# Chunked selective-scan block followed by a top-two mixture-of-experts layer

A Trainium2 kernel in raw Bass, and a series of changes to it. Each change is traced through the code, then its result is given.

The kernel normalises x, projects it in chunks, applies a four-tap convolution and runs 64 scan steps, one for each of 4 groups and 16 states. It then projects back, routes tokens to the best two of 16 experts and evaluates all experts with combine weights that are zero where an expert is not chosen. The tensor engine spreads the B and C rows over the partitions with the selector matrix sel, the Scalar engine writes the decays into PSUM, gpsimd forms the products in the three-slot ring u, and the Vector engine scans and weighs. The last 16 scan steps, which belong to the second half of the batch, are interleaved with the expert matmuls of the first half. All buffers have fixed addresses, and counted semaphores such as u_r, Bs_r, scan_r and xsh_r order the engines.

## The inputs

The reference program's inputs, by name, type and shape:

~~~text
x: float32 [4, 128, 16, 16]
L0_conv_norm_g: float32 [128]
L0_conv_norm_b: float32 [128]
L0_conv_in_proj_w: float32 [128, 32]
L0_conv_conv_w: float32 [64, 4]
L0_conv_conv_b: float32 [64]
L0_conv_x_proj_w: float32 [34, 64]
L0_conv_dt_proj_w: float32 [64, 2]
L0_conv_dt_proj_b: float32 [64]
L0_conv_A_log: float32 [64, 16]
L0_conv_D_param: float32 [64]
L0_conv_out_proj_w: float32 [32, 64]
L0_conv_proj_w: float32 [128, 128]
L0_conv_proj_b: float32 [128]
L0_conv_skip_scale: float32 [1]
L0_ffn_router_w: float32 [16, 128]
L0_ffn_gate_w: float32 [16, 128, 256]
L0_ffn_up_w: float32 [16, 128, 256]
L0_ffn_down_w: float32 [16, 256, 128]
~~~

## The kernel

This version passes the check below.

~~~python
from contextlib import ExitStack
import numpy as np
import concourse.bass as bass
from concourse import mybir
P = 128
BATCH, C, T = 4, 128, 256
CHUNKS, DM, DI = 4, 32, 64
PAIRS = CHUNKS // 2
NS = 16
RANK = 2
TAPS = 4
E, F = 16, 256
FH = F // P
HALVES = 2
N = BATCH * T // HALVES
GROUPS = HALVES * PAIRS
DTK = 2 * RANK + 1
LN2 = float(np.log(2.0))
LOG1P = (2.00000001, 0.66666317, 0.40024839, 0.27961494, 0.28174741)
BLK = N // P
EPS_IN, EPS = 1e-6, 1e-5
WCH = 2
CHUNKS_W = 2 * E // WCH
SCAN0, SCAN1 = 0, PAIRS * NS
STEPS = GROUPS * NS
POOL0 = 3 * NS
POOL_SLOTS = 20
FRONT_W = 8
PIECES = 9
F32, F32R, U32 = mybir.dt.float32, mybir.dt.float32r, mybir.dt.uint32
ALU, ACT = mybir.AluOpType, mybir.ActivationFunctionType
COLS = {}
_at = 0
for _name, _width in (("norm_g", 1), ("norm_b", 1), ("proj_b", 1), ("skip", 1), ("conv_w", TAPS), ("conv_b", 1),
                      ("D", 1), ("A_log", NS), ("in_x", P), ("in_z", P), ("bc", P), ("dt_in", 2 * RANK),
                      ("dt_out", P), ("out", 2 * DM), ("proj", P), ("router", E)):
    COLS[_name] = (_at, _at + _width)
    _at += _width
NPACK = _at
def build(nc, x, params, gate_w, up_w, down_w, out):
    with ExitStack() as ctx:
        def sb(name, shape, dt=F32):
            return ctx.enter_context(nc.sbuf_tensor(name, shape, dt))
        bank = [ctx.enter_context(nc.psum_tensor(f"bank{i}", [P, N], F32)) for i in range(8)]
        DECAY = (0, 1)
        STATE_SUM = (7, 6, 7)
        BACK = ((4, 5, 6), (0, 1, 2))
        YSUM, SPREAD = 6, 7
        B_BANK = 2
        def c_bank(k):
            return 3 + k % 3 if k < SCAN1 else 3
        def c_before(k):
            return max((j + 1 for j in range(k) if c_bank(j) == c_bank(k)), default=0)
        def gate_bank(k, f):
            return 0 if k >= E and f else 4
        def up_bank(k, f):
            return 1 if k >= E and f else 5
        X = sb("X", [P, HALVES, N])
        par = sb("par", [P, NPACK])
        W_hi = [sb("Wg_hi", [P, E, F], F32R), sb("Wu_hi", [P, E, F], F32R)]
        W_lo = [sb("Wg_lo", [P, E, F], F32R), sb("Wu_lo", [P, E, F], F32R)]
        Wd = sb("Wd", [P, E, FH, C])
        mean_w = sb("mean_w", [P, P])
        var_in_w = sb("var_in_w", [P, P])
        cst = sb("cst", [P, 4])
        ident = sb("ident", [P, P])
        iota_e = sb("iota_e", [P, BLK, E])
        sel = sb("sel", [P, NS, P], F32R)
        sel_e = sb("sel_e", [P // 2, E], F32R)
        unit = sb("unit", [P, 32])
        A = sb("A", [P, NS])
        xm = sb("xm", [P, HALVES, N])
        sq = sb("sq", [P, HALVES, N])
        chk = sb("chk", [P, HALVES, N])
        xc = sb("xc", [P, GROUPS, N])
        zs = sb("zs", [P, GROUPS, N])
        dt = sb("dt", [P, GROUPS, N])
        dtx = sb("dtx", [P, GROUPS, N])
        BC = sb("BC", [P, GROUPS, N], F32R)
        y = sb("y", [P, GROUPS, N])
        ring = sb("ring", [P, 3 + 2 + 2 + 3, N])
        u, Bs, h, hc = ring[:, 0:3], ring[:, 3:5], ring[:, 5:7], ring[:, 7:10]
        L = sb("L", [P, BLK, E])
        top = sb("top", [P, BLK, 8])
        topi = sb("topi", [P, BLK, 8], U32)
        topf = sb("topf", [P, BLK, 2])
        w01 = sb("w01", [P, BLK, 2])
        e1 = sb("e1", [P, BLK, 1])
        oh = sb("oh", [P, 2, BLK, E])
        cpad = sb("cpad", [P, BLK, P // 2])
        CE = sb("CE", [P // 2, HALVES, N], F32R)
        tn_hi = sb("tn_hi", [P, HALVES, N], F32R)
        tn_lo = sb("tn_lo", [P, HALVES, N], F32R)
        xs_hi = sb("xs_hi", [P, 2, N], F32R)
        xs_lo = sb("xs_lo", [P, 2, N], F32R)
        xs = xc[:, 0, :]
        th = dt[:, 0:FH]
        hid = (y[:, 0:FH], zs[:, 0:FH])
        tn = xm
        dtr = ring[0:DTK, 5:5 + GROUPS]
        lr = ring[:, 0:GROUPS]
        lw = dtx
        stage = (sq[:, 0], sq[:, 1])
        eps_in, eps, zero, mln2 = (cst[:, i:i + 1] for i in range(4))
        def p(name):
            a, b = COLS[name]
            return par[:, a:b]
        names = ("x_in0 x_in1 par_in wd_in const0 const1 ident_r sel0 sel1 sel_r sele_r A_r cen_r sq_r mean_r var_r ln_r "
                 "rstd_r norm_r chk_r xi_r z_r conv_r xc_r zs_r bc_r dtraw_r dtr_r dtp_r bch_r bcl_r abs_r lz_r lw_r "
                 "lq_r lp_r dt_r dtx_r pB pC Bs_r dA_r u_r scan_r hc_r red_r acc_r yg_r y_r op_r y2_r y3_r "
                 "pj_r x1_r tn_r tnh_r tnl_r lg_r L_r top_r topi_r topf_r dif_r ex_r sum_r w0_r w1_r eq_r ow_r ce_r "
                 "tr_r ceh_r cel_r ceb_r xs_r xsh_r xsl_r g_r up_r th_r m_r hid_r yd_r res_r out_d "
                 "w_hi w_lo").split() + [f"w_in{c}" for c in range(CHUNKS_W)]
        S = {n: ctx.enter_context(nc.semaphore(n)) for n in names}
        def acc_count(k):
            return sum(1 for i in range(POOL0, k) if i % NS)
        def beside(slot):
            steps = [i for i in range(POOL_SLOTS) if i % 5 != 4]
            if slot in steps:
                return POOL0 + steps.index(slot)
            return STEPS if slot == POOL_SLOTS else None
        def back_pieces(e):
            first = POOL_SLOTS // FH + 1
            i, room = e - first, E - first
            return range(PIECES * i // room, PIECES * (i + 1) // room) if i >= 0 else ()
        block = ctx.enter_context(nc.Block())
        @block.sync
        def _(sp):
            for hb in range(HALVES):
                sp.dma_start(X[:, hb, :].rearrange("p (b t) -> p b t", t=T),
                             x[2 * hb:2 * hb + 2].rearrange("b c t -> c b t")).then_inc(S[f"x_in{hb}"], 16)
            for c in range(CHUNKS_W):
                if c >= 2:
                    sp.wait_ge(S["w_lo"], c - 1)
                else:
                    sp.wait_ge(S["norm_r"], c + 1)
                src = (gate_w, up_w)[c * WCH // E][c * WCH % E:c * WCH % E + WCH]
                sp.dma_start(stage[c % 2].rearrange("p (e f) -> p e f", f=F), src.rearrange("e h f -> h e f"))\
                    .then_inc(S[f"w_in{c}"], 16)
                if c == 3:
                    sp.dma_start(Wd[:], down_w.rearrange("e (f p) h -> p e f h", p=P)).then_inc(S["wd_in"], 16)
            for hb in range(HALVES):
                sp.wait_ge(S["res_r"], hb + 1)
                sp.dma_start(out[2 * hb:2 * hb + 2].rearrange("b c t -> c b t"),
                             X[:, hb, :].rearrange("p (b t) -> p b t", t=T)).then_inc(S["out_d"], 16)
            sp.wait_ge(S["out_d"], 16 * HALVES)
        @block.gpsimd
        def _(pool):
            g = nc.gpsimd
            g.memset(mean_w[:], 1.0 / C).then_inc(S["const0"], 1)
            g.memset(var_in_w[:], (1.0 + EPS) / C).then_inc(S["const0"], 1)
            for i, value in enumerate((EPS_IN * EPS, EPS, 0.0, -LN2)):
                g.memset(cst[:, i:i + 1], value).then_inc(S["const0"], 1)
            g.memset(unit[:], 0.0).then_inc(S["sel0"], 1)
            pool.wait_ge(S["sel0"], 1)
            for q in range(4):
                v = unit[32 * q:32 * q + 32, :]
                g.affine_select(out=v, in_=v, compare_op=ALU.not_equal, fill=1.0, base=0,
                                pattern=[[-1, 32]], channel_multiplier=1).then_inc(S["sel1"], 1)
            pool.wait_ge(S["sel1"], 4)
            g.memset(dtr, 1.0).then_inc(S["const1"], 1)
            g.memset(cpad[:], 0.0).then_inc(S["const1"], 1)
            g.iota(iota_e[:], pattern=[[0, BLK], [1, E]], base=0, channel_multiplier=0,
                   allow_small_or_imprecise_dtypes=True).then_inc(S["const1"], 1)
            g.memset(ident[:], 0.0).then_inc(S["sel0"], 1)
            pool.wait_ge(S["sel0"], 2)
            g.affine_select(out=ident[:], in_=ident[:], compare_op=ALU.not_equal, fill=1.0, base=0,
                            pattern=[[-1, P]], channel_multiplier=1).then_inc(S["ident_r"], 1)
            def split_rest(c):
                pool.wait_ge(S["w_hi"], c + 1)
                w, es = c * WCH // E, slice(c * WCH % E, c * WCH % E + WCH)
                g.tensor_tensor(W_lo[w][:, es], stage[c % 2].rearrange("p (e f) -> p e f", f=F),
                                W_hi[w][:, es].bitcast(F32), ALU.subtract).then_inc(S["w_lo"], 1)
            for c in range(FRONT_W):
                split_rest(c)
            for gr in range(GROUPS):
                pool.wait_ge(S["dt_r"], gr + 1)
                g.tensor_tensor(dtx[:, gr, :], dt[:, gr, :], xc[:, gr, :], ALU.mult).then_inc(S["dtx_r"], 1)
            def scan_input(k):
                pool.wait_ge(S["Bs_r"], k + 1)
                if k >= 3:
                    pool.wait_ge(S["scan_r"], 2 * (k - 2))
                g.tensor_tensor(u[:, k % 3], dtx[:, k // NS, :], Bs[:, k % 2], ALU.mult).then_inc(S["u_r"], 1)
            def add_state(k):
                if k > POOL0:
                    pool.wait_ge(S["hc_r"], k + 1)
                    pool.wait_ge(S["acc_r"], acc_count(k))
                    g.tensor_tensor(y[:, k // NS, :], y[:, k // NS, :], hc[:, k % 3], ALU.add).then_inc(S["acc_r"], 1)
            def split_scaled(k):
                pool.wait_ge(S["xsh_r"], k + 1)
                if k >= 2:
                    pool.wait_ge(S["up_r"], FH * (k - 1))
                g.tensor_tensor(xs_lo[:, k % 2, :], xs, xs_hi[:, k % 2, :].bitcast(F32), ALU.subtract)\
                    .then_inc(S["xsl_r"], 1)
            pool.wait_ge(S["dtx_r"], GROUPS)
            for k in range(SCAN0, POOL0):
                scan_input(k)
                if k >= 4 and k % 2 == 0 and FRONT_W + k // 2 - 2 < CHUNKS_W:
                    split_rest(FRONT_W + k // 2 - 2)
            scan_input(POOL0)
            split_scaled(0)
            for slot in range(FH * E):
                k = beside(slot)
                if k is not None:
                    if k + 1 < STEPS:
                        scan_input(k + 1)
                    add_state(k - 1)
                if slot % FH == 0 and slot // FH + 1 < E:
                    split_scaled(slot // FH + 1)
            for e in range(E):
                split_scaled(E + e)
        @block.scalar
        def _(act):
            a = nc.scalar
            act.dma_start(par[:], params).then_inc(S["par_in"], 16)
            a.preload_act_table_set("natural_log_exp_and_others")
            act.wait_ge(S["par_in"], 16)
            act.wait_ge(S["const0"], 6)
            a.activation(A[:], p("A_log"), ACT.Exp, bias=zero).then_inc(S["A_r"], 1)
            def square(hb, n):
                act.wait_ge(S["cen_r"], n + 1)
                a.activation(sq[:, hb, :], xm[:, hb, :], ACT.Square, bias=zero).then_inc(S["sq_r"], 1)
            def inverse_std(hb, n, b, bias):
                act.wait_ge(S["var_r"], n + 1)
                a.activation(sq[:, hb, :], bank[b][:], ACT.Ln, bias=bias).then_inc(S["ln_r"], 1)
                act.wait_ge(S["ln_r"], n + 1)
                a.activation(sq[:, hb, :], sq[:, hb, :], ACT.Exp, scale=-0.5, bias=zero).then_inc(S["rstd_r"], 1)
            def round_weights(c):
                act.wait_ge(S[f"w_in{c}"], 16)
                w, es = c * WCH // E, slice(c * WCH % E, c * WCH % E + WCH)
                a.activation(W_hi[w][:, es], stage[c % 2].rearrange("p (e f) -> p e f", f=F), ACT.Copy)\
                    .then_inc(S["w_hi"], 1)
            for hb in range(HALVES):
                square(hb, hb)
            for hb in range(HALVES):
                inverse_std(hb, hb, 2 + hb, eps_in)
            a.preload_act_table_set("silu_and_others")
            for gr in range(GROUPS):
                act.wait_ge(S["z_r"], gr + 1)
                a.activation(zs[:, gr, :], bank[gr][:], ACT.Silu, bias=zero).then_inc(S["zs_r"], 1)
            for gr in range(GROUPS):
                act.wait_ge(S["conv_r"], TAPS * GROUPS - GROUPS + gr + 1)
                a.activation(xc[:, gr, :], y[:, gr, :], ACT.Silu, bias=p("conv_b")).then_inc(S["xc_r"], 1)
            a.preload_act_table_set("sigmoid_and_others")
            act.wait_ge(S["const1"], 3)
            for gr in range(GROUPS):
                act.wait_ge(S["dtraw_r"], gr + 1)
                a.activation(dtr[0:2 * RANK, gr, :], bank[gr][0:2 * RANK, :], ACT.Copy).then_inc(S["dtr_r"], 1)
                act.wait_ge(S["bc_r"], gr + 1)
                a.activation(BC[:, gr, :], bank[4 + gr][:], ACT.Copy).then_inc(S["bch_r"], 1)
            for gr in range(GROUPS):
                for c in range(gr * FRONT_W // GROUPS, (gr + 1) * FRONT_W // GROUPS):
                    round_weights(c)
                act.wait_ge(S["dtp_r"], gr + 1)
                a.activation(dt[:, gr, :], bank[gr][:], ACT.Abs, bias=zero).then_inc(S["abs_r"], 1)
                act.wait_ge(S["abs_r"], gr + 1)
                a.activation(dt[:, gr, :], dt[:, gr, :], ACT.Sigmoid, scale=-1.0, bias=mln2).then_inc(S["lz_r"], 1)
                act.wait_ge(S["lz_r"], gr + 1)
                a.activation(lw[:, gr, :], dt[:, gr, :], ACT.Square, bias=zero).then_inc(S["lw_r"], 1)
            a.preload_act_table_set("natural_log_exp_and_others")
            def copy_b(k):
                act.wait_ge(S["pB"], k + 1)
                if k >= 2:
                    act.wait_ge(S["u_r"], k - 1)
                a.activation(Bs[:, k % 2], bank[B_BANK][:], ACT.Copy).then_inc(S["Bs_r"], 1)
            def decay(k):
                if k >= 2:
                    act.wait_ge(S["scan_r"], 2 * (k - 1))
                s = k % NS
                a.activation(bank[DECAY[k % 2]][:], dt[:, k // NS, :], ACT.Exp, scale=A[:, s:s + 1], bias=zero)\
                    .then_inc(S["dA_r"], 1)
            def scan_step(k):
                if k + 3 < STEPS:
                    copy_b(k + 3)
                if k + 2 < STEPS:
                    decay(k + 2)
            act.wait_ge(S["A_r"], 2)
            act.wait_ge(S["dt_r"], GROUPS)
            for k in range(3):
                copy_b(k)
            for k in range(2):
                decay(k)
            for k in range(SCAN0, SCAN1):
                scan_step(k)
                if k % 2 and FRONT_W + k // 2 < CHUNKS_W:
                    round_weights(FRONT_W + k // 2)
            def back(hb, i):
                bk = BACK[hb]
                if i == 2:
                    square(hb, HALVES + 2 * hb)
                if i in (3, 6):
                    a.preload_act_table_set("natural_log_exp_and_others")
                if i == 3:
                    inverse_std(hb, HALVES + 2 * hb, bk[2], eps)
                if i == 5:
                    square(hb, HALVES + 2 * hb + 1)
                if i == 6:
                    inverse_std(hb, HALVES + 2 * hb + 1, bk[2], eps)
                    act.wait_ge(S["tn_r"], hb + 1)
                    a.activation(tn_hi[:, hb, :], tn[:, hb, :], ACT.Copy).then_inc(S["tnh_r"], 1)
                if i == 7:
                    act.wait_ge(S["dif_r"], hb + 1)
                    a.activation(e1[:], e1[:], ACT.Exp, bias=zero).then_inc(S["ex_r"], 1)
                if i == 8:
                    act.wait_ge(S["tr_r"], BLK * (hb + 1))
                    a.activation(CE[:, hb, :], bank[bk[1]][0:64, :], ACT.Copy).then_inc(S["ceh_r"], 1)
            def round_scaled(k):
                act.wait_ge(S["xs_r"], k + 1)
                if k >= 2:
                    act.wait_ge(S["up_r"], FH * (k - 1))
                a.activation(xs_hi[:, k % 2, :], xs, ACT.Copy).then_inc(S["xsh_r"], 1)
            def gate_tanh(k, f):
                act.wait_ge(S["g_r"], FH * k + f + 1)
                if k:
                    act.wait_ge(S["hid_r"], FH * (k - 1) + f + 1)
                a.activation(th[:, f, :], bank[gate_bank(k, f)][:], ACT.Tanh, scale=0.5, bias=zero).then_inc(S["th_r"], 1)
            for k in range(SCAN1, POOL0):
                scan_step(k)
                if k % 2:
                    back(0, (k - SCAN1) // 2)
            back(0, PIECES - 1)
            a.preload_act_table_set("exp_and_others")
            round_scaled(0)
            for k in range(HALVES * E):
                for f in range(FH):
                    gate_tanh(k, f)
                    j = beside(FH * k + f)
                    if j is not None and j < STEPS:
                        scan_step(j)
                    if f == 0 and k + 1 < HALVES * E and k != E - 1:
                        round_scaled(k + 1)
                if k < E:
                    for i in back_pieces(k):
                        back(1, i)
                if k == E - 1:
                    round_scaled(E)
        @block.vector
        def _(dve):
            v = nc.vector
            def centre(hb, n, b, src):
                dve.wait_ge(S["mean_r"], n + 1)
                v.tensor_tensor(xm[:, hb, :], src, bank[b][:], ALU.subtract).then_inc(S["cen_r"], 1)
            def scale(hb, n, name="norm_r"):
                dve.wait_ge(S["rstd_r"], n + 1)
                v.tensor_tensor(xm[:, hb, :], xm[:, hb, :], sq[:, hb, :], ALU.mult).then_inc(S[name], 1)
            for hb in range(HALVES):
                centre(hb, hb, hb, X[:, hb, :])
            dve.wait_ge(S["sel1"], 4)
            v.tensor_copy(sel[:].rearrange("r s (j d) -> r s j d", j=2),
                          unit[:].rearrange("r (j s o) -> r s j o", j=2, o=1).broadcast_to([P, NS, 2, DI]))\
                .then_inc(S["sel_r"], 1)
            v.tensor_scalar(sel_e[:], unit[0:64, 0:E], 0.5, None, ALU.mult).then_inc(S["sele_r"], 1)
            dve.wait_ge(S["A_r"], 1)
            v.tensor_scalar(A[:], A[:], -1.0, None, ALU.mult).then_inc(S["A_r"], 1)
            for hb in range(HALVES):
                scale(hb, hb)
            dve.wait_ge(S["par_in"], 16)
            for hb in range(HALVES):
                dve.wait_ge(S["norm_r"], hb + 1)
                v.tensor_scalar(chk[:, hb, :], xm[:, hb, :], p("norm_g"), p("norm_b"), ALU.mult, ALU.add)\
                    .then_inc(S["chk_r"], 1)
            cw = COLS["conv_w"][0]
            for tap in range(TAPS):
                for gr in range(GROUPS):
                    w = par[:, cw + TAPS - 1 - tap:cw + TAPS - tap]
                    src = bank[4 + gr][:].rearrange("p (b t) -> p b t", t=T)[:, :, 0:T - tap]
                    dst = y[:, gr, :].rearrange("p (b t) -> p b t", t=T)[:, :, tap:T]
                    if tap == 0:
                        dve.wait_ge(S["xi_r"], gr + 1)
                        v.tensor_scalar(dst, src, w, None, ALU.mult).then_inc(S["conv_r"], 1)
                    else:
                        dve.wait_ge(S["conv_r"], (tap - 1) * GROUPS + gr + 1)
                        v.scalar_tensor_tensor(dst, src, w, dst, ALU.mult, ALU.add).then_inc(S["conv_r"], 1)
            for gr in range(GROUPS):
                dve.wait_ge(S["bch_r"], gr + 1)
                for r in (slice(32, 64), slice(96, 128)):
                    v.tensor_tensor(BC[r, gr, :], bank[4 + gr][r, :], BC[r, gr, :].bitcast(F32), ALU.subtract)\
                        .then_inc(S["bcl_r"], 1)
            for gr in range(GROUPS):
                dve.wait_ge(S["lw_r"], gr + 1)
                v.tensor_scalar(lr[:, gr, :], lw[:, gr, :], LOG1P[4], LOG1P[3], ALU.mult, ALU.add).then_inc(S["lq_r"], 1)
            for i in (None, 2, 1):
                for gr in range(GROUPS):
                    dve.wait_ge(S["lq_r"], (0 if i is None else 3 - i) * GROUPS + gr + 1)
                    v.scalar_tensor_tensor(lr[:, gr, :], lr[:, gr, :], 0.0 if i is None else LOG1P[i], lw[:, gr, :],
                                           ALU.add, ALU.mult).then_inc(S["lq_r"], 1)
            for gr in range(GROUPS):
                dve.wait_ge(S["lq_r"], 3 * GROUPS + gr + 1)
                v.scalar_tensor_tensor(lr[:, gr, :], lr[:, gr, :], LOG1P[0], dt[:, gr, :], ALU.add, ALU.mult)\
                    .then_inc(S["lp_r"], 1)
            for gr in range(GROUPS):
                dve.wait_ge(S["lp_r"], gr + 1)
                v.scalar_tensor_tensor(dt[:, gr, :], bank[gr][:], 0.0, lr[:, gr, :], ALU.max, ALU.add)\
                    .then_inc(S["dt_r"], 1)
            def scan(k):
                dve.wait_ge(S["dA_r"], k + 1)
                dve.wait_ge(S["u_r"], k + 1)
                if k >= 2:
                    dve.wait_ge(S["hc_r"], k - 1)
                for b in range(2):
                    t = slice(b * T, (b + 1) * T)
                    v.tensor_tensor_scan(h[:, k % 2, t], bank[DECAY[k % 2]][:, t], u[:, k % 3, t], 0.0,
                                         ALU.mult, ALU.add).then_inc(S["scan_r"], 1)
            def weigh(k):
                dve.wait_ge(S["pC"], k + 1)
                dve.wait_ge(S["scan_r"], 2 * (k + 1))
                if k >= 3:
                    dve.wait_ge(S["red_r"], min(k - 2, POOL0))
                if k - 3 > POOL0:
                    dve.wait_ge(S["acc_r"], acc_count(k - 2))
                dst = y[:, k // NS, :] if k == POOL0 else hc[:, k % 3]
                v.tensor_tensor(dst, h[:, k % 2], bank[c_bank(k)][:], ALU.mult).then_inc(S["hc_r"], 1)
            def finish_group(gr):
                if gr < GROUPS - 1:
                    dve.wait_ge(S["red_r"], NS * (gr + 1))
                    total = bank[STATE_SUM[gr]][:]
                else:
                    dve.wait_ge(S["acc_r"], acc_count(STEPS))
                    total = y[:, gr, :]
                v.scalar_tensor_tensor(y[:, gr, :], xc[:, gr, :], p("D"), total, ALU.mult, ALU.add)\
                    .then_inc(S["yg_r"], 1)
                dve.wait_ge(S["yg_r"], gr + 1)
                v.tensor_tensor(y[:, gr, :], y[:, gr, :], zs[:, gr, :], ALU.mult).then_inc(S["y_r"], 1)
            def back(hb, i):
                bk = BACK[hb]
                if i == 0:
                    finish_group(PAIRS * hb + 1)
                if i == 1:
                    dve.wait_ge(S["op_r"], hb + 1)
                    v.scalar_tensor_tensor(chk[:, hb, :], chk[:, hb, :], p("skip"), bank[bk[0]][:], ALU.mult, ALU.add)\
                        .then_inc(S["y2_r"], 1)
                if i == 2:
                    centre(hb, HALVES + 2 * hb, bk[1], chk[:, hb, :])
                if i == 3:
                    scale(hb, HALVES + 2 * hb)
                    dve.wait_ge(S["norm_r"], HALVES + hb + 1)
                    v.tensor_scalar(chk[:, hb, :], xm[:, hb, :], p("norm_g"), p("norm_b"), ALU.mult, ALU.add)\
                        .then_inc(S["y3_r"], 1)
                if i == 4:
                    dve.wait_ge(S["pj_r"], hb + 1)
                    v.scalar_tensor_tensor(X[:, hb, :], bank[bk[0]][:], p("proj_b"), X[:, hb, :], ALU.add, ALU.add)\
                        .then_inc(S["x1_r"], 1)
                if i == 5:
                    centre(hb, HALVES + 2 * hb + 1, bk[1], X[:, hb, :])
                if i == 6:
                    scale(hb, HALVES + 2 * hb + 1, "tn_r")
                    dve.wait_ge(S["tnh_r"], hb + 1)
                    v.tensor_tensor(tn_lo[:, hb, :], tn[:, hb, :], tn_hi[:, hb, :].bitcast(F32), ALU.subtract)\
                        .then_inc(S["tnl_r"], 1)
                if i == 7:
                    dve.wait_ge(S["lg_r"], hb + 1)
                    v.tensor_copy(L[:].rearrange("p b e -> p (b e)"), bank[bk[0]][:, 0:BLK * E]).then_inc(S["L_r"], 1)
                    dve.wait_ge(S["L_r"], hb + 1)
                    for b in range(BLK):
                        v.max(top[:, b, :], L[:, b, :]).then_inc(S["top_r"], 1)
                    for b in range(BLK):
                        dve.wait_ge(S["top_r"], BLK * hb + b + 1)
                        v.max_index(topi[:, b, :], top[:, b, :], L[:, b, :]).then_inc(S["topi_r"], 1)
                    v.tensor_tensor(e1[:], top[:, :, 1:2], top[:, :, 0:1], ALU.subtract).then_inc(S["dif_r"], 1)
                    dve.wait_ge(S["topi_r"], BLK * (hb + 1))
                    v.tensor_copy(topf[:], topi[:, :, 0:2]).then_inc(S["topf_r"], 1)
                if i == 8:
                    dve.wait_ge(S["topf_r"], hb + 1)
                    for j in range(2):
                        v.tensor_tensor(oh[:, j], iota_e[:], topf[:, :, j:j + 1].broadcast_to([P, BLK, E]),
                                        ALU.is_equal).then_inc(S["eq_r"], 1)
                    dve.wait_ge(S["ex_r"], hb + 1)
                    v.tensor_scalar(w01[:, :, 0:1], e1[:], 1.0, None, ALU.add).then_inc(S["sum_r"], 1)
                    dve.wait_ge(S["sum_r"], hb + 1)
                    v.reciprocal(w01[:, :, 0:1], w01[:, :, 0:1]).then_inc(S["w0_r"], 1)
                    dve.wait_ge(S["w0_r"], hb + 1)
                    v.tensor_tensor(w01[:, :, 1:2], e1[:], w01[:, :, 0:1], ALU.mult).then_inc(S["w1_r"], 1)
                    dve.wait_ge(S["w1_r"], hb + 1)
                    for j in range(2):
                        dve.wait_ge(S["eq_r"], 2 * hb + j + 1)
                        v.tensor_tensor(oh[:, j], oh[:, j], w01[:, :, j:j + 1].broadcast_to([P, BLK, E]), ALU.mult)\
                            .then_inc(S["ow_r"], 1)
                    dve.wait_ge(S["ow_r"], 2 * hb + 2)
                    for part in range(2):
                        v.tensor_tensor(cpad[:, :, 32 * part:32 * part + E], oh[:, 0], oh[:, 1], ALU.add)\
                            .then_inc(S["ce_r"], 1)
                    dve.wait_ge(S["ceh_r"], hb + 1)
                    v.tensor_tensor(CE[32:64, hb, :], bank[bk[1]][32:64, :], CE[32:64, hb, :].bitcast(F32),
                                    ALU.subtract).then_inc(S["cel_r"], 1)
            def scale_tokens(k):
                dve.wait_ge(S["ceb_r"], k + 1)
                if k:
                    dve.wait_ge(S["xsl_r"], k)
                v.tensor_tensor(xs, tn[:, k // E, :], bank[SPREAD][:], ALU.mult).then_inc(S["xs_r"], 1)
            def gate(k, f):
                dve.wait_ge(S["th_r"], FH * k + f + 1)
                v.scalar_tensor_tensor(th[:, f, :], th[:, f, :], 1.0, bank[gate_bank(k, f)][:], ALU.add, ALU.mult)\
                    .then_inc(S["m_r"], 1)
            def hidden(k, f):
                dve.wait_ge(S["up_r"], FH * k + f + 1)
                dve.wait_ge(S["m_r"], FH * k + f + 1)
                if k >= 2:
                    dve.wait_ge(S["yd_r"], FH * (k - 2) + f + 1)
                v.tensor_tensor(hid[k % 2][:, f, :], th[:, f, :], bank[up_bank(k, f)][:], ALU.mult).then_inc(S["hid_r"], 1)
            for k in range(SCAN0, SCAN1):
                scan(k)
                if k:
                    weigh(k - 1)
                if k == NS + 3:
                    finish_group(0)
            for k in range(SCAN1, POOL0):
                scan(k)
                weigh(k - 1)
                if k % 2:
                    back(0, (k - SCAN1) // 2)
            weigh(POOL0 - 1)
            back(0, PIECES - 1)
            finish_group(2)
            scale_tokens(0)
            for k in range(HALVES * E):
                for f in range(FH):
                    gate(k, f)
                    j = beside(FH * k + f)
                    if j is not None and j < STEPS:
                        scan(j)
                    hidden(k, f)
                    if j is not None and j > POOL0:
                        weigh(j - 1)
                    if f == 0 and k + 1 < HALVES * E and k != E - 1:
                        scale_tokens(k + 1)
                if k < E:
                    for i in back_pieces(k):
                        back(1, i)
                if k % E == E - 1:
                    if k == E - 1:
                        scale_tokens(E)
                    hb = k // E
                    dve.wait_ge(S["yd_r"], (k + 1) * FH)
                    v.tensor_tensor(X[:, hb, :], X[:, hb, :], bank[YSUM][:], ALU.add).then_inc(S["res_r"], 1)
        @block.tensor
        def _(pe):
            t = nc.tensor
            pe.wait_ge(S["const0"], 2)
            def mm(o, w, r, name, start=True, stop=True):
                return t.matmul(o, w, r, start=start, stop=stop).then_inc(S[name], 1)
            def mean(b, src):
                mm(bank[b][:], mean_w[:], src, "mean_r")
            def variance(hb, n, b, w):
                pe.wait_ge(S["sq_r"], n + 1)
                mm(bank[b][:], w[:], sq[:, hb, :], "var_r")
            for hb in range(HALVES):
                pe.wait_ge(S[f"x_in{hb}"], 16)
                mean(hb, X[:, hb, :])
            for hb in range(HALVES):
                variance(hb, hb, 2 + hb, var_in_w)
            pe.wait_ge(S["par_in"], 16)
            for hb in range(HALVES):
                pe.wait_ge(S["chk_r"], hb + 1)
                for q in range(PAIRS):
                    rows = slice(64 * q, 64 * q + 64)
                    mm(bank[4 + 2 * hb + q][:], p("in_x")[rows], chk[rows, hb, :], "xi_r")
            pe.wait_ge(S["cen_r"], HALVES)
            pe.wait_ge(S["ln_r"], HALVES)
            for hb in range(HALVES):
                for q in range(PAIRS):
                    rows = slice(64 * q, 64 * q + 64)
                    mm(bank[2 * hb + q][:], p("in_z")[rows], chk[rows, hb, :], "z_r")
            for gr in range(GROUPS):
                pe.wait_ge(S["xc_r"], gr + 1)
                pe.wait_ge(S["zs_r"], gr + 1)
                mm(bank[gr][0:2 * RANK, :], p("dt_in"), xc[:, gr, :], "dtraw_r")
                mm(bank[4 + gr][:], p("bc"), xc[:, gr, :], "bc_r")
            for gr in range(GROUPS):
                pe.wait_ge(S["dtr_r"], gr + 1)
                mm(bank[gr][:], p("dt_out")[0:DTK], dtr[:, gr, :], "dtp_r")
            pe.wait_ge(S["sel_r"], 1)
            pe.wait_ge(S["ident_r"], 1)
            pe.wait_ge(S["bcl_r"], 2 * GROUPS)
            pe.wait_ge(S["dt_r"], GROUPS)
            def sum_state(k):
                gr, s = divmod(k, NS)
                if k == 2 * NS:
                    pe.wait_ge(S["yg_r"], 2)
                elif s == 0 and gr:
                    pe.wait_ge(S["hc_r"], k)
                pe.wait_ge(S["hc_r"], k + 1)
                mm(bank[STATE_SUM[gr]][:], ident[:], hc[:, k % 3], "red_r", s == 0, s == NS - 1)
            def spread_b(k):
                if k:
                    pe.wait_ge(S["Bs_r"], k)
                mm(bank[B_BANK][:], sel[0:64, k % NS, :], BC[0:64, k // NS, :], "pB")
            def spread_c(k):
                if c_before(k):
                    pe.wait_ge(S["hc_r"], c_before(k))
                mm(bank[c_bank(k)][:], sel[64:128, k % NS, :], BC[64:128, k // NS, :], "pC")
            for k in range(3):
                spread_b(k)
            for k in range(2):
                spread_c(k)
            for k in range(SCAN0, SCAN1):
                spread_b(k + 3)
                if k + 2 < SCAN1:
                    spread_c(k + 2)
                if k >= 2:
                    sum_state(k - 2)
            def back(hb, i):
                bk = BACK[hb]
                if i == 1:
                    for q in range(PAIRS):
                        pe.wait_ge(S["y_r"], 2 * hb + q + 1)
                        o = t.matmul(bank[bk[0]][64 * q:64 * q + 64, :], p("out"), y[:, 2 * hb + q, :],
                                     start=True, stop=True)
                    o.then_inc(S["op_r"], 1)
                if i == 2:
                    pe.wait_ge(S["y2_r"], hb + 1)
                    mean(bk[1], chk[:, hb, :])
                if i == 3:
                    variance(hb, HALVES + 2 * hb, bk[2], mean_w)
                if i == 4:
                    pe.wait_ge(S["y3_r"], hb + 1)
                    mm(bank[bk[0]][:], p("proj"), chk[:, hb, :], "pj_r")
                if i == 5:
                    pe.wait_ge(S["x1_r"], hb + 1)
                    mean(bk[1], X[:, hb, :])
                if i == 6:
                    variance(hb, HALVES + 2 * hb + 1, bk[2], mean_w)
                if i == 7:
                    pe.wait_ge(S["tn_r"], hb + 1)
                    for b in range(BLK):
                        o = t.matmul(bank[bk[0]][:, b * E:(b + 1) * E], tn[:, hb, b * P:(b + 1) * P], p("router"),
                                     start=True, stop=True)
                    o.then_inc(S["lg_r"], 1)
                if i == 8:
                    pe.wait_ge(S["ce_r"], 2 * (hb + 1))
                    for b in range(BLK):
                        t.transpose(bank[bk[1]][0:64, b * P:(b + 1) * P], cpad[:, b, :], ident[:])\
                            .then_inc(S["tr_r"], 1)
            def spread_gate(k):
                pe.wait_ge(S["cel_r"], k // E + 1)
                if k:
                    pe.wait_ge(S["xs_r"], k)
                mm(bank[SPREAD][:], sel_e[:, k % E:k % E + 1].broadcast_to([P // 2, P]), CE[:, k // E, :], "ceb_r")
            def product(b, w, k, f, hi, lo, name):
                ws = slice(f * P, (f + 1) * P)
                t.matmul(bank[b][:], W_hi[w][:, k % E, ws], hi, start=True, stop=False)
                t.matmul(bank[b][:], W_hi[w][:, k % E, ws], lo, start=False, stop=False)
                mm(bank[b][:], W_lo[w][:, k % E, ws], hi, name, False, True)
            def down(k, f):
                pe.wait_ge(S["hid_r"], FH * k + f + 1)
                e = k % E
                if e == 0 and f == 0 and k:
                    pe.wait_ge(S["res_r"], k // E)
                mm(bank[YSUM][:], Wd[:, e, f, :], hid[k % 2][:, f, :], "yd_r",
                   e == 0 and f == 0, e == E - 1 and f == FH - 1)
            for k in range(SCAN1, POOL0):
                spread_b(k + 3)
                sum_state(k - 2)
                spread_c(k)
                if k % 2:
                    back(0, (k - SCAN1) // 2)
            sum_state(POOL0 - 2)
            sum_state(POOL0 - 1)
            back(0, PIECES - 1)
            pe.wait_ge(S["sele_r"], 1)
            pe.wait_ge(S["wd_in"], 16)
            pe.wait_ge(S["w_lo"], CHUNKS_W)
            pe.wait_ge(S["yg_r"], 3)
            spread_gate(0)
            for k in range(HALVES * E):
                hb = k // E
                if k == E:
                    pe.wait_ge(S["cel_r"], HALVES)
                for f in range(FH):
                    slot = FH * k + f
                    if f == 0:
                        pe.wait_ge(S["tnl_r"], hb + 1)
                    if slot:
                        pe.wait_ge(S["m_r"], slot if gate_bank(k, f) == gate_bank((slot - 1) // FH, 1 - f) else slot - 1)
                    product(gate_bank(k, f), 0, k, f, tn_hi[:, hb, :], tn_lo[:, hb, :], "g_r")
                    j = beside(slot)
                    if j is not None:
                        if j + 3 < STEPS:
                            spread_b(j + 3)
                        if j > POOL0:
                            spread_c(j - 1)
                    if f == 0:
                        pe.wait_ge(S["xsl_r"], k + 1)
                    if slot:
                        pe.wait_ge(S["hid_r"], slot if up_bank(k, f) == up_bank((slot - 1) // FH, 1 - f) else slot - 1)
                    product(up_bank(k, f), 1, k, f, xs_hi[:, k % 2, :], xs_lo[:, k % 2, :], "up_r")
                    if f == 0 and k + 1 < HALVES * E and k != E - 1:
                        spread_gate(k + 1)
                    if k % E:
                        down(k - 1, f)
                if k < E:
                    for i in back_pieces(k):
                        back(1, i)
                if k % E == E - 1:
                    if k == E - 1:
                        spread_gate(E)
                    for f in range(FH):
                        down(k, f)
def kernel(**inputs):
    import concourse.bacc as bacc
    from concourse.bass_utils import run_bass_kernel_spmd as run
    a = {k.removeprefix("L0_"): np.asarray(v) for k, v in inputs.items()}
    par = np.zeros((P, NPACK), np.float32)
    def put(name, m, row=0, col=0):
        c0 = COLS[name][0] + col
        par[row:row + m.shape[0], c0:c0 + m.shape[1]] = m
    put("norm_g", a["conv_norm_g"][:, None])
    put("norm_b", a["conv_norm_b"][:, None])
    put("proj_b", a["conv_proj_b"][:, None])
    put("skip", np.broadcast_to(a["conv_skip_scale"][:, None], (P, 1)))
    put("proj", a["conv_proj_w"].T)
    put("router", a["ffn_router_w"].T)
    for j in range(2):
        for name, key in (("conv_b", "conv_conv_b"), ("D", "conv_D_param")):
            put(name, a[key][:, None], DI * j)
        put("conv_w", a["conv_conv_w"], DI * j)
        put("A_log", a["conv_A_log"], DI * j)
        put("dt_in", a["conv_x_proj_w"].T[:, 0:RANK], DI * j, RANK * j)
        put("dt_out", a["conv_dt_proj_w"].T, RANK * j, DI * j)
        put("dt_out", a["conv_dt_proj_b"][None, :], 2 * RANK, DI * j)
        put("out", a["conv_out_proj_w"].T, DI * j, DM * j)
        for part in range(2):
            for i in range(2):
                put("bc", a["conv_x_proj_w"].T[:, RANK + NS * i:RANK + NS * (i + 1)], DI * j, 64 * i + 32 * part + NS * j)
    for q in range(CHUNKS):
        put("in_x", a["conv_in_proj_w"].T[:, 0:DI], DM * q, DI * (q % 2))
        put("in_z", a["conv_in_proj_w"].T[:, DI:2 * DI], DM * q, DI * (q % 2))
    arrays = {"x": np.ascontiguousarray(a["x"].reshape(BATCH, C, T)), "params": par, "gate_w": a["ffn_gate_w"],
              "up_w": a["ffn_up_w"], "down_w": a["ffn_down_w"]}
    nc = bacc.Bacc("TRN2", target_bir_lowering=False, num_devices=1)
    args = [nc.dram_tensor(k, v.shape, F32, kind="ExternalInput").ap() for k, v in arrays.items()]
    out = nc.dram_tensor("out", (BATCH, C, T), F32, kind="ExternalOutput").ap()
    build(nc, *args, out)
    r = run(nc, [arrays], core_ids=[0])
    return r.results[0]["out"].reshape(BATCH, C, 16, 16)
~~~

## The check

Each version is built for the chip and then run in the instruction-level simulator with its race detector on. The run must end, and the outputs must be finite and agree with the reference within bounds. A version can fail by a data race (a PSUM bank conflict among them), a semaphore race, a deadlock, NaN or inf, wrong values, a read of memory that it has not written, or a refusal by the build. The simulator fills memory that was never written with NaN and refuses most reads of bytes that still belong to an earlier tile.

## Change 1, to the kernel above

~~~diff
--- before.py
+++ after.py
@@ -66,8 +66,7 @@
         ident = sb("ident", [P, P])
         iota_e = sb("iota_e", [P, BLK, E])
         sel = sb("sel", [P, NS, P], F32R)
-        sel_e = sb("sel_e", [P // 2, E], F32R)
-        unit = sb("unit", [P, 32])
+        sel_e = sb("sel_e", [P // 2, E, P], F32R)
         A = sb("A", [P, NS])
         xm = sb("xm", [P, HALVES, N])
         sq = sb("sq", [P, HALVES, N])
@@ -100,6 +99,8 @@
         dtr = ring[0:DTK, 5:5 + GROUPS]
         lr = ring[:, 0:GROUPS]
         lw = dtx
+        sel_tmp = y[:].rearrange("p g n -> p (g n)")
+        sel_e_tmp = dt[0:64].rearrange("p g n -> p (g n)")
         stage = (sq[:, 0], sq[:, 1])
         eps_in, eps, zero, mln2 = (cst[:, i:i + 1] for i in range(4))
         def p(name):
@@ -151,12 +152,12 @@
             g.memset(var_in_w[:], (1.0 + EPS) / C).then_inc(S["const0"], 1)
             for i, value in enumerate((EPS_IN * EPS, EPS, 0.0, -LN2)):
                 g.memset(cst[:, i:i + 1], value).then_inc(S["const0"], 1)
-            g.memset(unit[:], 0.0).then_inc(S["sel0"], 1)
+            g.memset(sel_tmp, 0.0).then_inc(S["sel0"], 1)
             pool.wait_ge(S["sel0"], 1)
             for q in range(4):
-                v = unit[32 * q:32 * q + 32, :]
+                v = sel_tmp[32 * q:32 * q + 32, :].rearrange("r (s j d) -> r s j d", s=NS, j=2)
                 g.affine_select(out=v, in_=v, compare_op=ALU.not_equal, fill=1.0, base=0,
-                                pattern=[[-1, 32]], channel_multiplier=1).then_inc(S["sel1"], 1)
+                                pattern=[[-1, NS], [-NS, 2], [0, DI]], channel_multiplier=1).then_inc(S["sel1"], 1)
             pool.wait_ge(S["sel1"], 4)
             g.memset(dtr, 1.0).then_inc(S["const1"], 1)
             g.memset(cpad[:], 0.0).then_inc(S["const1"], 1)
@@ -166,6 +167,13 @@
             pool.wait_ge(S["sel0"], 2)
             g.affine_select(out=ident[:], in_=ident[:], compare_op=ALU.not_equal, fill=1.0, base=0,
                             pattern=[[-1, P]], channel_multiplier=1).then_inc(S["ident_r"], 1)
+            g.memset(sel_e_tmp, 0.0).then_inc(S["sel0"], 1)
+            pool.wait_ge(S["sel0"], 3)
+            for part in range(2):
+                v = sel_e_tmp[32 * part:32 * part + E, :].rearrange("r (e m) -> r e m", e=E)
+                g.affine_select(out=v, in_=v, compare_op=ALU.not_equal, fill=0.5, base=0,
+                                pattern=[[-1, E], [0, P]], channel_multiplier=1).then_inc(S["sel1"], 1)
+            pool.wait_ge(S["sel1"], 6)
             def split_rest(c):
                 pool.wait_ge(S["w_hi"], c + 1)
                 w, es = c * WCH // E, slice(c * WCH % E, c * WCH % E + WCH)
@@ -252,6 +260,7 @@
                 for c in range(gr * FRONT_W // GROUPS, (gr + 1) * FRONT_W // GROUPS):
                     round_weights(c)
                 act.wait_ge(S["dtp_r"], gr + 1)
+                act.wait_ge(S["sele_r"], 1)
                 a.activation(dt[:, gr, :], bank[gr][:], ACT.Abs, bias=zero).then_inc(S["abs_r"], 1)
                 act.wait_ge(S["abs_r"], gr + 1)
                 a.activation(dt[:, gr, :], dt[:, gr, :], ACT.Sigmoid, scale=-1.0, bias=mln2).then_inc(S["lz_r"], 1)
@@ -346,10 +355,7 @@
             for hb in range(HALVES):
                 centre(hb, hb, hb, X[:, hb, :])
             dve.wait_ge(S["sel1"], 4)
-            v.tensor_copy(sel[:].rearrange("r s (j d) -> r s j d", j=2),
-                          unit[:].rearrange("r (j s o) -> r s j o", j=2, o=1).broadcast_to([P, NS, 2, DI]))\
-                .then_inc(S["sel_r"], 1)
-            v.tensor_scalar(sel_e[:], unit[0:64, 0:E], 0.5, None, ALU.mult).then_inc(S["sele_r"], 1)
+            v.tensor_copy(sel[:].rearrange("p s m -> p (s m)"), sel_tmp).then_inc(S["sel_r"], 1)
             dve.wait_ge(S["A_r"], 1)
             v.tensor_scalar(A[:], A[:], -1.0, None, ALU.mult).then_inc(S["A_r"], 1)
             for hb in range(HALVES):
@@ -359,6 +365,7 @@
                 dve.wait_ge(S["norm_r"], hb + 1)
                 v.tensor_scalar(chk[:, hb, :], xm[:, hb, :], p("norm_g"), p("norm_b"), ALU.mult, ALU.add)\
                     .then_inc(S["chk_r"], 1)
+            dve.wait_ge(S["sel_r"], 1)
             cw = COLS["conv_w"][0]
             for tap in range(TAPS):
                 for gr in range(GROUPS):
@@ -371,6 +378,8 @@
                     else:
                         dve.wait_ge(S["conv_r"], (tap - 1) * GROUPS + gr + 1)
                         v.scalar_tensor_tensor(dst, src, w, dst, ALU.mult, ALU.add).then_inc(S["conv_r"], 1)
+            dve.wait_ge(S["sel1"], 6)
+            v.tensor_copy(sel_e[:].rearrange("p e m -> p (e m)"), sel_e_tmp).then_inc(S["sele_r"], 1)
             for gr in range(GROUPS):
                 dve.wait_ge(S["bch_r"], gr + 1)
                 for r in (slice(32, 64), slice(96, 128)):
@@ -634,7 +643,7 @@
                 pe.wait_ge(S["cel_r"], k // E + 1)
                 if k:
                     pe.wait_ge(S["xs_r"], k)
-                mm(bank[SPREAD][:], sel_e[:, k % E:k % E + 1].broadcast_to([P // 2, P]), CE[:, k // E, :], "ceb_r")
+                mm(bank[SPREAD][:], sel_e[:, k % E, :], CE[:, k // E, :], "ceb_r")
             def product(b, w, k, f, hi, lo, name):
                 ws = slice(f * P, (f + 1) * P)
                 t.matmul(bank[b][:], W_hi[w][:, k % E, ws], hi, start=True, stop=False)
~~~

The change builds both selectors at full width on gpsimd, in scratch views of y and dt, and has the Vector engine copy them into sel and a wider sel_e, so unit goes away. Two things are to be checked: whether the first convolution and Abs writes to y and dt follow the copies out, and whether the new affine_select patterns mark the elements that unit marked.

`v.tensor_copy(sel[:].rearrange("p s m -> p (s m)"), sel_tmp)` is the one reader of the selector in y, and it waits for `sel1` at 4. gpsimd also waits for 4 before it goes on, so the two later posts cannot stand in for a quadrant. The first convolution write to y stands behind `dve.wait_ge(S["sel_r"], 1)`. In dt, the two further selects raise `sel1` to 6, the Vector copy waits for 6 and posts `sele_r`, and every Abs stands behind `act.wait_ge(S["sele_r"], 1)`. gpsimd reaches 6 waiting only on its own posts, and the convolution needs nothing from Abs, so both writes follow the copies and no circle forms.

Per partition, y holds 4 × 512 = 2048 values, which is 16 × 2 × 64. Within a quadrant the pattern gives r − s − 16j, which is zero, and so filled with 1.0, at r = 16j + s for all 64 d. unit had its one at column r, and column 16j + s fed the same (s, j, d). In dt, r − e is zero on rows e and 32 + e, filled with 0.5 over 128 columns, and the other rows stay zero. Both selectors keep their values.

Verdict: it passes the check.

Result: the version passed the check.

## Change 2, on top of change 1

~~~diff
--- before.py
+++ after.py
@@ -205,13 +205,12 @@
                 scan_input(k)
                 if k >= 4 and k % 2 == 0 and FRONT_W + k // 2 - 2 < CHUNKS_W:
                     split_rest(FRONT_W + k // 2 - 2)
-            scan_input(POOL0)
             split_scaled(0)
             for slot in range(FH * E):
                 k = beside(slot)
                 if k is not None:
-                    if k + 1 < STEPS:
-                        scan_input(k + 1)
+                    if k < STEPS:
+                        scan_input(k)
                     add_state(k - 1)
                 if slot % FH == 0 and slot // FH + 1 < E:
                     split_scaled(slot // FH + 1)
~~~

The change removes the early scan_input(POOL0) on gpsimd and makes each slot of the later loop compute scan_input(k) in place of scan_input(k + 1). Two things are to be checked: whether scan(k) finds its own product in u when u_r lets it start, and whether gpsimd can reach each u_r count that copy_b awaits without first needing an xsh_r that the Scalar engine posts later.

The first loop calls `scan_input(k)` for steps 0 to 47. In the slot loop, `beside(slot)` gives steps 48 to 63 for the sixteen slots below 20 that are not every fifth one, and 64 for slot 20, which `if k < STEPS:` excludes. Each step is computed once and in step order, with one post of `u_r`, so the count k + 1 that `scan(k)` awaits belongs to its own product in `u[:, k % 3]`. Overwriting that slot waits for `scan_r` at 2(k − 2), both halves of scan(k − 3). The products match their scans.

`copy_b(k)` waits for `u_r` at k − 1. On the Scalar engine, `scan_step(47)` calls `copy_b(50)`, which needs 49 posts. gpsimd has made 48, and its next call is `split_scaled(0)`, which waits for `xsh_r` at 1; step 48 lies behind it in the slot loop. The first `xsh_r` post comes from `round_scaled(0)`, which the Scalar engine issues only after `scan_step(47)`. Scalar needs gpsimd's post 49, gpsimd needs Scalar's first `xsh_r`, and neither can advance. The Vector engine then stops in `back(0, PIECES - 1)`, since Scalar's `back(0, 7)` never posts `ex_r`, and the tensor engine stops behind it.

Verdict: it deadlocks.

Result: the version deadlocked.

~~~text
DeadlockException: Deadlock detected!
simulate(): machine quiescent with 24 timeline(s) still parked — deadlock:
  core 0 I-1846: parked on SemWait { wait: SyncWait { sync_type: semaphore, id: 163, ant_name: Some("ex_r"), wait_mode: sem_ge_imm, wait_value: Some(1), wait_reg: None }, receive_overhead_ns: 7 }
  core 0 I-1848: parked on DeviceAcquire { device: Engine { engine: DVE, component: WAIT_STAGE }, role: OTHER, parts: DeviceParts { mask: 65535, mode: 0 } }
  core 0 I-1850: parked on DeviceAcquire { device: Engine { engine: DVE, component: WAIT_STAGE }, role: OTHER, parts: DeviceParts { mask: 65535, mode: 0 } }
  core 0 I-1852: parked on DeviceAcquire { device: Engine { engine: DVE, component: WAIT_STAGE }, role: OTHER, parts: DeviceParts { mask: 65535, mode: 0 } }
[cut]
~~~

## Change 3, on top of change 1

~~~diff
--- before.py
+++ after.py
@@ -365,7 +365,6 @@
                 dve.wait_ge(S["norm_r"], hb + 1)
                 v.tensor_scalar(chk[:, hb, :], xm[:, hb, :], p("norm_g"), p("norm_b"), ALU.mult, ALU.add)\
                     .then_inc(S["chk_r"], 1)
-            dve.wait_ge(S["sel_r"], 1)
             cw = COLS["conv_w"][0]
             for tap in range(TAPS):
                 for gr in range(GROUPS):
~~~

The change removes the Vector engine's wait on sel_r that stood between the norm_g and norm_b step and the convolution. Two things are to be checked: whether the remaining order keeps the convolution's first write to y behind the copy that reads sel_tmp, and whether the tensor engine still waits for sel_r before it reads sel.

On the Vector queue the copy out of `sel_tmp` is followed by the negation of A, two `scale(hb, hb)` and two instructions that write chk; only then comes the first convolution write to y. That write waits for `xi_r` at 1. The matmul posting it waits for `chk_r` at 1, the chk instruction posting that waits for `norm_r` at 1, and `scale(0, 0)`, which posts that, is queued behind the copy. The Trainium skill's page "PSUM — Partial Sum Buffer" calls this queue strict FIFO, and its page "VectorE: DVE Perf Modes" puts an instruction's last input read ahead of its pipeline flush. The hazard is a write after a read, and five Vector instructions plus this chain of three counts lie between. gpsimd's own writes to y were already awaited by `dve.wait_ge(S["sel1"], 4)` before the copy.

`sel` is read only in `spread_b` and `spread_c`. The tensor engine keeps `pe.wait_ge(S["sel_r"], 1)` ahead of its first `spread_b(0)`, and the copy still posts `sel_r` once on completion. The line taken out guarded y alone on the Vector engine, so sel is complete when the matmuls read it.

Verdict: it passes the check.

Result: the version passed the check.

## Change 4, on top of change 1

~~~diff
--- before.py
+++ after.py
@@ -205,7 +205,6 @@
                 scan_input(k)
                 if k >= 4 and k % 2 == 0 and FRONT_W + k // 2 - 2 < CHUNKS_W:
                     split_rest(FRONT_W + k // 2 - 2)
-            scan_input(POOL0)
             split_scaled(0)
             for slot in range(FH * E):
                 k = beside(slot)
~~~

The change deletes the gpsimd call scan_input(POOL0) that stood before split_scaled(0) and leaves the slot loop as it was. Two things are to be checked: whether u[:, POOL0 % 3] holds the product for step POOL0 when scan(POOL0) reads it, and whether u_r reaches every count that copy_b and scan wait for.

The first loop calls `scan_input` for steps 0 to 47. In the slot loop, `beside(0)` is 48, and the call there is `scan_input(k + 1)`, step 49, written to `u[:, 1]`. With the deleted line gone, no call computes step 48, so `u[:, 0]` would still hold the product of step 45. `u_r` could reach only 63, while `scan(63)` awaits 64. These faults lie in the slot loop, and the engines stop before it.

`copy_b(k)` waits for `u_r` at k − 1. In the last pass of `for k in range(SCAN1, POOL0):` the Scalar engine runs `scan_step(47)`, which calls `copy_b(50)` and needs 49 posts. gpsimd has made 48 and now stands in `split_scaled(0)`, waiting for `xsh_r` at 1. Only `round_scaled(0)` posts that first count, and the Scalar engine issues it after `scan_step(47)`. Scalar waits for a post that gpsimd can make only beyond `split_scaled(0)`, and gpsimd waits for one that Scalar can make only beyond `copy_b(50)`. The Vector engine then stays in `back(0, PIECES - 1)` without `ex_r`, which Scalar's `back(0, 7)` would post, and the tensor engine waits on it for `ce_r`.

Verdict: it deadlocks.

Result: the version deadlocked.

~~~text
DeadlockException: Deadlock detected!
simulate(): machine quiescent with 24 timeline(s) still parked — deadlock:
  core 0 I-1843: parked on SemWait { wait: SyncWait { sync_type: semaphore, id: 163, ant_name: Some("ex_r"), wait_mode: sem_ge_imm, wait_value: Some(1), wait_reg: None }, receive_overhead_ns: 7 }
  core 0 I-1845: parked on DeviceAcquire { device: Engine { engine: DVE, component: WAIT_STAGE }, role: OTHER, parts: DeviceParts { mask: 65535, mode: 0 } }
  core 0 I-1847: parked on DeviceAcquire { device: Engine { engine: DVE, component: WAIT_STAGE }, role: OTHER, parts: DeviceParts { mask: 65535, mode: 0 } }
  core 0 I-1849: parked on DeviceAcquire { device: Engine { engine: DVE, component: WAIT_STAGE }, role: OTHER, parts: DeviceParts { mask: 65535, mode: 0 } }
[cut]
~~~
